# A change to a kernel

A Trainium2 kernel in raw Bass. Each change is traced through the code before it is run; then its result is given, and at the end why.

## The inputs

From the reference program:

~~~python
kernel_name = 'mk_gnn_preln_d4_gnn_r8_5c6352'
~~~

The reference program's inputs, by name, type and shape:

~~~text
x: float32 [3750, 256]
src: int32 [63750]
dst: int32 [63750]
edge_attr_64: float32 [63750, 64]
edge_type_8: int32 [63750]
L0_gnn_conv_weights: float32 [8, 4, 256, 64]
L0_gnn_attn_l: float32 [8, 4, 64]
L0_gnn_attn_r: float32 [8, 4, 64]
L0_gnn_h_bias: float32 [256]
L1_gnn_W: float32 [256, 10]
L1_gnn_bias: float32 [10]
L1_gnn_cluster_emb: float32 [10, 256]
L2_gnn_eps: float32 []
L2_gnn_ee_w1: float32 [64, 256]
L2_gnn_ee_b1: float32 [256]
L2_gnn_ee_w2: float32 [256, 256]
L2_gnn_ee_b2: float32 [256]
L2_gnn_w1: float32 [256, 1024]
L2_gnn_b1: float32 [1024]
L2_gnn_g1: float32 [1024]
L2_gnn_be1: float32 [1024]
L2_gnn_w2: float32 [1024, 1024]
L2_gnn_b2: float32 [1024]
L2_gnn_g2: float32 [1024]
L2_gnn_be2: float32 [1024]
L2_gnn_w3: float32 [1024, 256]
L2_gnn_b3: float32 [256]
L2_gnn_bn_g: float32 [256]
L2_gnn_bn_b: float32 [256]
L3_gnn_gamma: float32 [256]
L3_gnn_beta: float32 [256]
L3_gnn_W_l: float32 [256, 256]
L3_gnn_b_l: float32 [256]
L3_gnn_W_r: float32 [256, 256]
~~~

## The kernel

This version passes the check below. Parts that the changes do not touch are left out, as marked.

~~~python
from contextlib import ExitStack
import concourse.bass as bass
from concourse import mybir
P = 128
F32 = mybir.dt.float32
BF16 = mybir.dt.bfloat16
I32 = mybir.dt.int32
ALU = mybir.AluOpType
ACT = mybir.ActivationFunctionType
AX = mybir.AxisListType.X
DVE = mybir.EngineType.DVE
PE = mybir.EngineType.PE
BIG = 1e30
LN_EPS = 1e-5
class Steps:
    def __init__(self, eng, sem):
        self.eng, self.sem, self.n, self.u, self.per = eng, sem, 0, None, 0
    def __call__(self, ins):
        self.n += 1
        ins.then_inc(self.sem, 1)
        self.eng.wait_ge(self.sem, self.n if self.u is None else self.u * self.per + self.n)
    def enter(self, u, per):
        self.u, self.per, self.first = u, per, self.n
    def leave(self, trips):
        assert self.n - self.first == self.per, (self.n - self.first, self.per)
        self.n, self.u = self.first + trips * self.per, None
def gnn(nc, x, src, dst, edge_attr, edge_type, conv_w, attn_l, attn_r, h_bias, gcn_w, gcn_b, cluster,
# ... lines 28 to 42 left out
    T = LB * LT
    IT = T // 10
    IL = IT // 2
# ... lines 46 to 48 left out
    assert D == 2 * P and R * D == 2048 and NT % 2 == 0 and AW >= N + P and T * P >= E and EFULL == T - 2
    RW = D + H
    NB = 20
    NS = T // NB
    HB_ = H * NB
    assert NS * NB == T and R * RW * 2 + 4096 <= 8256
# ... lines 55 to 58 left out
    TR = T - 1
# ... lines 60 to 63 left out
    rel_d = nc.dram_tensor("rel_d", (T * P,), BF16).ap()
    key_d = nc.dram_tensor("key_d", (T * P,), F32).ap()
    xb_d = nc.dram_tensor("xb_d", (NPAD, D), F32).ap()
    with ExitStack() as ctx:
# ... lines 68 to 74 left out
        SL = sb("SL", [P, 10, D])
# ... lines 76 to 82 left out
        VAL = sb("VAL", [P, T], BF16)
        IDENT = sb("IDENT", [P, P])
        IOTA = sb("IOTA", [P, P])
        IOTP = sb("IOTP", [P, 2])
# ... lines 87 to 111 left out
        HSF = HS.rearrange("p a n -> p (a n)")
        XF = X[:, :, :].rearrange("p t n -> p (t n)")
        SLF = SL[:, :, :].rearrange("p a n -> p (a n)")
# ... lines 115 to 122 left out
        DI, SI, TI = (SLF[0:LT, 512 * i:512 * i + 512].bitcast(I32) for i in range(3))
        DF, SF = (SLF[0:LT, 1536 + 512 * i:2048 + 512 * i] for i in range(2))
        RELF = SLF[0:LT, 0:512]
        TM = HSF[:, 0:T * R].rearrange("p (t r) -> p t r", r=R)
        OHT = HSF[:, 4000:5280].bitcast(BF16).rearrange("p (h q e) -> p h q e", h=2, q=2)
        ELS = HSF[:, 6560:6560 + NT * RH].rearrange("p (t r) -> p t r", r=RH)
        CONT = SLF[0:HB_, 0:1614].bitcast(BF16)[:, 0:NS * (P + 1)].rearrange("p (b e) -> p b e", b=NS)
        HB = SLF[:, 1664:1664 + D]
        EXT = SLF[:, 1920:1920 + 2 * NB * (H + 1)].rearrange("p (i k c) -> p i k c", i=2, k=NB)
        SEL = SLF[0:HB_, 2120:2504].rearrange("p (c n) -> p c n", c=3)
        ET = XF[:, 0:HB_]
        FS, MX, GX = (XF[0:HB_, 128 + P * i:256 + P * i] for i in range(3))
        ARG, EXS = XF[0:HB_, 512:513 + P], XF[0:HB_, 704:705 + P]
        SFR, SBR, KF4, KB4 = (XF[0:1, 896 + 128 * i:896 + 128 * i + H * (NB + 1)] for i in range(4))
        CFB = XF[0:1, 1408:1408 + 2 * HB_].rearrange("o (i n) -> o i n", i=2)
        FOLLOWS, FOLLOWED, JOINS = (XF[0:1, 1600 + 264 * i:1864 + 264 * i].bitcast(BF16)[:, 0:NS * (NB + 1)]
# ... lines 139 to 147 stand in the diff
        KEY, MULT = XF[:, 2560:2560 + T], XF[:, 3060:3060 + T]
        KEYT = HSF[0:LT, 6816:7328]
        SAME = XF[:, 3560:3688].bitcast(BF16).rearrange("p (i n) -> p i n", i=2)
        BROW = OHB[0:1, 320:320 + T]
# ... lines 152 to 158 stand in the diff
        ERB = SA[:, 3200:3200 + (NT + 1) * 3 * RH // 2].bitcast(BF16)
        AW_ = SA[:, 3072:3200].rearrange("p (c n) -> p c n", c=2)
        JR, WR, KR, LR = (BG[0:1, 512 * i:512 * i + T + 1] for i in range(4))
        HTR = BG[:, 15360:15872].rearrange("p (i c n) -> p i c n", i=2, c=2)
        HT1 = BG[:, 0:NT * D].rearrange("p (i c n) -> p i c n", i=NT, c=2)
        CSR = AL[:, D:2 * D].rearrange("p (c n) -> p c n", c=2)
        OH = OHB[:, :].rearrange("p (k n) -> p k n", k=10)
        EA = [XF[:, 3688 + 256 * i:3944 + 256 * i].rearrange("p (k n) -> p k n", k=4) for i in range(3)]
        EAT = [XF[0:ED + 1, 4456 + 512 * i:4968 + 512 * i].rearrange("p (k n) -> p k n", k=4) for i in range(2)]
        HM = [XF[:, 5480 + 1024 * i:6504 + 1024 * i].rearrange("p (k n) -> p k n", k=4) for i in range(2)]
        FIRST = BG[0:LT, 3584:3584 + LB * NPAD // 2].bitcast(BF16).rearrange("p (b n) -> p b n", b=LB)
        OWN, OWNR = (BG[0:LT, 11264 + LB * K * i:11264 + LB * K * (i + 1)].rearrange("p (b k) -> p b k", b=LB)
# ... lines 171 to 181 left out
        W2S = BG[:, 4864:13056].rearrange("p (c n) -> p c n", c=KH)
        W3S = BG[:, 13056:15104].rearrange("p (c n) -> p c n", c=KH)
        STRS = [SLF[0:K, 0:20 * P], BG[0:K, 10240:10240 + 10 * P]]
        ZR = AL[:, :].rearrange("p (i n) -> p i n", i=2)
        H1T = SLF[:, 0:2048].rearrange("p (i c n) -> p i c n", i=2, c=KH)
        HIN = OHB[:, 0:512].rearrange("p (i c n) -> p i c n", i=2, c=2)
        H2R = OHB[:, 512:1024].rearrange("p (i n) -> p i n", i=2)
        WRAW = AG[:, 1, 0:1024].rearrange("p (w o n) -> p w o n", w=2, o=2)
        WLR = AG[:, 1, 1024:2048].rearrange("p (w c n) -> p w c n", w=2, c=2)
        BLR = AG[:, 1, 2048:2304]
        GMR, BTR = BG[:, 15104:15360], OHB[:, 1024:1280]
        HR = SLF[:, 2048:2560].rearrange("p (i n) -> p i n", i=2)
# ... lines 194 to 201 stand in the diff
        VBK = OHB[0:K3, 0:512]
        REST = OHB[:, :].rearrange("p (t n) -> p t n", t=5)
        SPLIT3 = BG[:, 2048:13568].bitcast(BF16).rearrange("p (t a n) -> p t a n", t=NT, a=3)
        def slots(*places):
            return [v[:, o:o + 512].bitcast(BF16) for v, o in places]
        AR = [slots(*((BG, 512 * k) for k in range(7))),
              slots(*((AL, 512 * k) for k in range(4)), *((BG, 13568 + 512 * k) for k in range(3))),
              slots(*((SUMS[:, 2, :], 2304 + 512 * k) for k in range(2)), *((AL, 512 * k) for k in range(4)),
                    (SUMS[:, 2, :], 3328))]
        NR = 7
        GROUPS = [(1024 * g, min(1024, 512 + N - 1024 * g)) for g in range(-(-AD // 1024))]
        S = {}
        def s(name):
            if name not in S:
                S[name] = sem(name)
            return S[name]
        PSF = PS[:, :, :].rearrange("p a n -> p (a n)")
        SUM_AT = [PSF[:, 1024 * i + P:1024 * i + 6 * P] for i in range(3)]
        KEY_AT = [PSF[:, 1024 * i:1024 * i + P] for i in range(3)]
# ... lines 221 to 245 left out
        def mine(eng, ins, name, value):
            ins.then_inc(s(name), 1)
            eng.wait_ge(s(name), value)
        def pairs(eng, step=None, per=0):
            assert NJ % 3 == 0
            first = step.n if step else 0
            with eng.Fori(0, NJ // 3) as w:
                for b in range(3):
                    if step:
                        step.enter(3 * w + b, per)
                    yield 3 * w + b
                    if step:
                        assert step.n - first == per
# ... lines 259 to 264 stand in the diff
            return ap.broadcast_to(shape)
        def rows(d, t):
            return d[bass.ds(t * P, P), :]
        block = ctx.enter_context(nc.Block())
        @block.sync
        def _(sp):
            def load(dst_ap, src_ap, name):
                sp.dma_start(dst_ap, src_ap).then_inc(s(name), 16)
            def row(ap, n):
                return ap.partition_broadcast(n)
            sp.wait_ge(s("edge_pads"), 4)
            for a, t in ((dst, DI), (src, SI), (edge_type, TI)):
# ... lines 277 to 289 left out
            sp.wait_ge(s("x_tail_zero"), 1)
# ... lines 291 to 296 left out
            with nc.allow_non_contiguous_dma(reason="small weight columns"):
# ... lines 298 to 302 left out
                load(GB[:, :], row(gcn_b, P), "small_in")
                load(B2C, ee_b2.rearrange("(c p) -> p c", p=P), "small_in")
                load(B1C, ee_b1.rearrange("(c p) -> p c", p=P), "small_in")
                load(SC2, eps.partition_broadcast(P), "small_in")
                for c in range(2):
                    load(ZR[:, 0, c * K:(c + 1) * K], cluster.rearrange("k (c p) -> c p k", p=P)[c], "small_in")
                for i, a in enumerate((g1, be1, g2, be2)):
                    load(COL8[:, i, :], a.rearrange("(c p) -> p c", p=P), "small_in")
            sp.wait_ge(s("dve_mark"), DVE_MARKS["relq_ready"])
            load(rel_d.rearrange("(b t e) -> t b e", b=LB, e=P), RELQ.rearrange("t (b e) -> t b e", b=LB), "rel_out")
            load(key_d.rearrange("(b t e) -> t b e", b=LB, e=P), KEYT.rearrange("t (b e) -> t b e", b=LB), "key_out")
            sp.wait_ge(s("n0_tp"), NT)
# ... lines 315 to 325 stand in the diff
                    sp.wait_ge(s("ea_used"), v - 2)
                n = min(4, EFULL - 4 * v)
                load(EA[v % 3][:, 0:n, :], edge_attr[4 * v * P:(4 * v + n) * P, :].rearrange("(k p) f -> p k f", p=P),
                     f"ea_in{v % 3}")
                if n < 4:
                    load(EA[v % 3][0:ETAIL, n, :], edge_attr[EFULL * P:E, :], f"ea_in{v % 3}")
            def x_back(t0, t1, name):
                load(X[:, t0:t1, :], xb_d[t0 * P:t1 * P, :].rearrange("(t p) d -> p t d", p=P), name)
            sp.wait_ge(s("ex_ps"), NS)
            x_back(0, SOFT_TILES, "x_back0")
            sp.wait_ge(s("dve_mark"), DVE_MARKS["loop_done"])
            x_back(SOFT_TILES, NT, "x_back1")
            def adjacency(p, g, t):
                n, (c0, w) = adj(p, g, t), GROUPS[g]
                if n >= NR:
                    sp.wait_ge(s("a_used"), n - NR + 1)
# ... lines 342 to 348 left out
            for k in range(4):
                sp.wait_ge(a_set[k], 16 * len(range(k, TR, 4)))
            sp.wait_ge(s("dve_mark"), DVE_MARKS["y_ready"])
            adjacency_from(0, 0, every)
            adjacency_from(1, 0, NR)
            sp.wait_ge(s("a_used"), every)
            load(W1S, w1.rearrange("(c p) n -> p c n", p=P), "mlp_in")
            for q in range(NT // 5):
                adjacency_from(1, max(NR, 5 * q - 5), 5 * q)
                sp.wait_ge(s("n2_hr"), 5 * q + 5)
# ... lines 359 to 372 left out
            for c, used in ((5, 24), (6, 26), (7, 29)):
                sp.wait_ge(s("a_used"), 2 * every - NT + used)
                w2_rows(c)
            sp.wait_ge(s("a_used"), 2 * every)
            sp.wait_ge(s("mlp_in"), 16)
            load(W3S, w3.rearrange("(c p) n -> p c n", p=P), "mlp_in")
            for i in range(2):
                sp.wait_ge(s(f"h2_out{i}"), 16 * 3)
            for j in pairs(sp):
                for i in range(2):
                    sp.wait_ge(s(f"h2r_free{i}"), j + 1)
                    load(H2R[:, i, :], rows(h2_d, 2 * j + i), f"h2r_in{i}")
# ... lines 385 to 387 left out
            assert {adj(2, 0, t) % NR for t in range(3)} == {0, 1, NR - 1}
            adjacency_from(2, 0, 3)
            for i in range(2):
                sp.wait_ge(s(f"m_y{i}"), NJ)
            adjacency_from(2, 3, every)
            for q in range(NT // 5):
                sp.wait_ge(s("o_ready"), 5 * q + 5)
# ... lines 395 to 397 left out
            sp.wait_ge(s("out"), 16 * (NT // 5 + 1))
            for i in range(2):
                sp.wait_ge(s(f"stage_out{i}"), 16 * NJ)
        @block.gpsimd
        def _(pool):
# ... lines 403 to 408 left out
            pool.iota(IOTP[:, :], pattern=[[P, 2]], base=0, channel_multiplier=1,
# ... lines 410 to 414 left out
            for t in range(NT):
                pool.dma_start(rows(a_d, t).rearrange("p (a n) -> p a n", a=2),
                               bc(ZRO.unsqueeze(1), [P, 2, AD // 2])).then_inc(s("a_zero"), 16)
# ... lines 418 to 426 left out
            def scatter(t):
                pool.indirect_dma_start(
                    a_d.rearrange("n (w o) -> (n w) o", o=1), bass.IndirectOffsetOnAxis(ap=IDXS[:, t:t + 1], axis=0),
                    VAL[:, t:t + 1], None,
                ).then_inc(a_set[t % 4], 16)
            def gather(t):
                if t >= 3 * NB:
                    pool.wait_ge(s("agg_ps"), t - 3 * NB + 1 + 20)
                pool.indirect_dma_start(
                    RING[:, t // NB % 3, t % NB, :], None, feat_d.rearrange("n (r d) -> (n r) d", r=R),
                    bass.IndirectOffsetOnAxis(ap=IDXST[:, t:t + 1], axis=0),
                ).then_inc(rows_in[t // NB % 3], 16)
            pool.wait_ge(s("x_biased"), 1)
# ... lines 440 to 458 stand in the diff
        def _(act):
            step = Steps(act, s("act_steps"))
            def rstd(l):
                act.wait_ge(s("norm_stats"), l + 1)
                act.activation(RS[:, :], MV[:, :, 1], ACT.Sqrt, bias=EPSC[:, 0:1]).then_inc(s("norm_sqrt"), 1)
                act.wait_ge(s("norm_scale"), l + 1)
            def norm_row(l, t):
                act.activation(ring(t), X[:, t, :], ACT.Relu, scale=RS[:, t:t + 1],
                               bias=NBI[:, t:t + 1]).then_inc(s(f"n{l}_hr"), 1)
            rstd(0)
            for t in range(NT):
                if t >= 10:
# ... lines 471 to 475 left out
            for t in range(NT):
# ... lines 477 to 487 left out
                act.dma_start(rows(feat_d, t), STAGE[:, i, :, :].rearrange("p r n -> p (r n)")).then_inc(s(f"stage_out{i}"), 16)
# ... lines 489 to 491 left out
            act.activation(SUMS[:, :, :].rearrange("p a n -> p (a n)"), bc(EPSC[:, 0:1], [P, 5 * AW]), ACT.Copy,
# ... lines 493 to 545 left out
            for g in range(NG):
                v = slice(GT * g, GT * (g + 1))
# ... lines 548 to 575 left out
            for q in range(NT // 5):
                v = slice(5 * q, 5 * q + 5)
# ... lines 578 to 608 left out
            def rows_first(p):
                act.wait_ge(s("l3_d"), 7 * p + 2)
                for i in range(2):
                    xt = X[:, bass.ds(2 * p + i, 1), :].rearrange("p a d -> p (a d)")
# ... lines 613 to 620 left out
            def rows_part(p, a):
                act.wait_ge(s("l3_d"), 7 * p + 5 + a)
                act.activation(PART[a][:, bass.ds(2 * p * D, 2 * D)], HR[:, :, :].rearrange("p i n -> p (i n)"),
# ... lines 624 to 629 left out
            def dense_pair(j, more, behind):
# ... lines 631 to 642 left out
                if more:
# ... lines 644 to 646 left out
                if more:
# ... lines 648 to 652 left out
            with act.Fori(0, NJ - 2) as w:
# ... lines 654 to 670 left out
        def _(pe):
            def turn(out_ap, in_ap, k):
                return pe.transpose(out_ap, in_ap, IDENT[0:k, 0:k])
            pe.sem_inc(s("agg_ps"), 20)
            pe.wait_ge(s("const_ready"), 3)
            pe.wait_ge(s("dve_mark"), DVE_MARKS["prep_ready"])
            for bank, a in enumerate((RELF, SF, STF, TF)):
                for b in range(LB):
                    last = turn(PS[:, bank, b * LT:(b + 1) * LT], a[:, b * P:(b + 1) * P], LT)
            for bank, q in ((4, 0), (5, 2)):
                for b in range(LB):
                    last = turn(PS[0:1, bank, b * LT:(b + 1) * LT], QC[:, q, b:b + 1], LT)
            for bank, e in ((6, 0), (7, P - 1)):
                for b in range(LB):
                    last = turn(PS[0:1, bank, b * LT:(b + 1) * LT], DF[:, b * P + e:b * P + e + 1], LT)
            last.then_inc(s("prep_t"), 1)
            pe.wait_ge(s("prep_used"), 1)
            def turn_ring(l, t):
# ... lines 689 to 692 left out
                turn(PS[:, bank, 0:P], ring(t)[:, 0:P], P)
                turn(PS[:, bank, P:D], ring(t)[:, P:D], P).then_inc(s(f"n{l}_tp"), 1)
# ... lines 695 to 702 left out
                        last = pe.matmul(PS[:, 4 + v // 8, (v % 8) * 2 * RH:(v % 8 + 1) * 2 * RH],
                                         HT[:, c, v * P:(v + 1) * P], AW_[:, c, :], start=(c == 0), stop=(c == 1))
                    if v % 8 == 7 or v == NT - 1:
                        last.then_inc(s("elr_ps"), 1)
            pe.wait_ge(s("elr_done"), 2 * 4)
            for c in range(2):
                last = pe.matmul(PS[:, 6, 0:K], CSR[:, c, :], GW[:, c, :], start=(c == 0), stop=(c == 1))
            last.then_inc(s("pe_mark"), 1)
            def table_part(t, q):
                pe.wait_ge(s("tab_free"), 4 * t + q + 1)
                for c in range(2):
                    last = pe.matmul(PS[:, 4 + q, :], HT[:, c, t * P:(t + 1) * P], WALL[:, c, q * 512:(q + 1) * 512],
# ... lines 715 to 721 stand in the diff
                    q = qs[5 * h + k]
                    pe.matmul(o, OHT[:, h, 0, k * P:(k + 1) * P], ERB[:, bass.ds(q, 3 * RH)], start=True, stop=False)
                    last = pe.matmul(o, OHT[:, h, 1, k * P:(k + 1) * P], ERB[:, bass.ds(q + 3 * RH, 3 * RH)],
                                     start=False, stop=True)
                last.then_inc(s("er_ps"), 1)
            pe.wait_ge(s("dve_mark"), DVE_MARKS["base_row"])
            pe.matmul(PS[:, 3, 0:T], ONES[0:1, :], BROW, start=True, stop=True).then_inc(s("pe_mark"), 1)
            halves = 0
            for n in range(4 * NT):
                table_part(n // 4, n % 4)
                if halves * 4 * NT <= n * 2 * IT:
                    u, h = halves // 2, halves % 2
# ... lines 734 to 739 left out
            assert halves == 2 * IT
            def soft_turn(b):
                pe.wait_ge(s("e_in"), b + 1)
                turn(PS_E, ET, P).then_inc(s("e_ps"), 1)
# ... lines 744 to 750 left out
            def soft_carry(b):
                pe.wait_ge(s("carry"), b + 1)
                for i in range(2):
                    last = turn(PS_CARRY[:, i:i + 1], CFB[:, i, :], 1)
                last.then_inc(s("carry_ps"), 1)
            def soft_back(b):
                pe.wait_ge(s("e_exp"), b + 1)
                turn(PS_EX, EXS[:, 0:P], HB_)
                pe.matmul(PS_RESC[:, 0:1], SEL[:, 0, :], EXS[:, P:P + 1], start=True, stop=False)
                pe.matmul(PS_RESC[:, 0:1], IDENT[0:1, :], ONES[0:1, 0:1], start=False, stop=True)
                for c in range(1, 3):
                    last = pe.matmul(PS_RESC[:, c:c + 1], SEL[:, c, :], EXS[:, P:P + 1], start=True, stop=True)
                last.then_inc(s("ex_ps"), 1)
# ... lines 764 to 771 stand in the diff
                pe.matmul(at[0:H + 1, 0:P], EXT[:, b % 2, k, :], OH[:, k % 10, :], start=True, stop=True)
                for c in range(2):
                    last = pe.matmul(at[:, (c + 1) * P:(c + 2) * P], RING[:, b % 3, k, c * P:(c + 1) * P],
                                     OH[:, k % 10, :], start=True, stop=True)
                last.then_inc(s("agg_ps"), 1)
            pe.wait_ge(s("sel_ready"), 1)
            def net_turn(v):
                pe.wait_ge(s(f"ea_in{v % 3}"), 16 * (v // 3 + 1) + (16 if v == NE - 1 else 0))
                if v == 1:
                    pe.wait_ge(s("ea_t"), 2)
                if v >= 2:
                    pe.wait_ge(s("hid_ready"), 2 * (v - 1) + 1)
                for k in range(2):
                    last = turn(EDGE_TURN[:, k * P:(k + 1) * P],
# ... lines 786 to 796 left out
            def hidden_sum(n):
# ... lines 798 to 802 left out
                pe.wait_ge(s("added"), n + 8)
# ... lines 804 to 838 left out
            def weight_sums():
                pe.wait_ge(s("added"), T + 10)
                for t in range(NT):
                    last = turn(PS_DEN[:, (H + 1) * t:(H + 1) * (t + 1)], SUMS[0:H + 1, 0, t * P:(t + 1) * P], H + 1)
                last.then_inc(s("pe_mark"), 1)
            def sums_turn(t):
                if t >= 2:
                    pe.wait_ge(s("f0_done"), t - 1)
                for c in range(2):
                    last = turn(PS_SUMS1[t % 2][:, c * P:(c + 1) * P], SUMS[:, c + 1, t * P:(t + 1) * P], P)
                last.then_inc(s("f0_tp"), 1)
            def row_turn(t):
# ... lines 851 to 853 left out
                for c in range(2):
                    last = turn(PS_ROW1[t % 2][:, c * P:(c + 1) * P], ring(t)[:, c * P:(c + 1) * P], P)
# ... lines 856 to 882 left out
            def cluster_turn(t):
                return turn(PS[:, 4 + t // 15, t % 15 * K3:(t % 15 + 1) * K3], ACC[0:K3, 1, t * P:(t + 1) * P], K3)
            pe.wait_ge(s("ys_ready"), 1)
            turned = 0
            for g, (c0, w) in enumerate(GROUPS):
                if g >= 2:
                    pe.wait_ge(s("d_free"), g - 1)
                if g == 2:
                    pe.wait_ge(s("deg_sb"), 8)
                    for b in range(LB):
                        last = turn(PS[0:LT, 7, b * K3:(b + 1) * K3], VBK[:, b * LT:(b + 1) * LT], K3)
# ... lines 894 to 909 left out
                while g >= 2 and (turned + 1) * P <= GROUPS[g - 1][0] - 512:
# ... lines 911 to 918 left out
            for q in range(NQ + 1):
                if q < NQ:
                    if q >= 4:
                        pe.wait_ge(s("g1_st"), q - 3)
                    for t in range(4 * q, min(4 * q + 4, NT)):
                        last = turn(PS[0:K, q % 4, (t % 4) * P:(t % 4 + 1) * P], Z[:, t, :], P)
# ... lines 925 to 947 left out
            def edge_part(i, j):
                for f in range(2):
                    for c in range(2):
                        last = pe.matmul(PS[:, 2 * i, f * P:(f + 1) * P], EW2[:, c, f * P:(f + 1) * P],
                                         HS[:, c, bass.ds((2 * j + i) * P, P)], start=(c == 0), stop=(c == 1))
# ... lines 953 to 972 left out
            def turn_hidden(i, j, l):
# ... lines 974 to 976 left out
                for c in range(KH):
                    last = turn(PS[:, 4 + 2 * i + c // 4, (c % 4) * P:(c % 4 + 1) * P], ZR[:, i, c * P:(c + 1) * P], P)
                last.then_inc(s(f"m_t{i}"), 1)
            def dense_pair(j, more):
# ... lines 981 to 986 left out
                if more:
# ... lines 988 to 990 left out
                if more:
# ... lines 992 to 994 left out
                if more:
# ... lines 996 to 1003 left out
            with pe.Fori(0, NJ - 1) as j:
# ... lines 1005 to 1007 left out
            for w in range(2):
                pe.wait_ge(s("m_out1"), NJ + 1)
                for c in range(2):
                    for o in range(2):
                        last = turn(PS[:, 6 + w, (2 * c + o) * P:(2 * c + o + 1) * P], WRAW[:, w, o, c * P:(c + 1) * P], P)
# ... lines 1013 to 1061 left out
        def _(dve):
            step = Steps(dve, s("dve_steps"))
            tt, ts, stt, cp = dve.tensor_tensor, dve.tensor_scalar, dve.scalar_tensor_tensor, dve.tensor_copy
# ... lines 1065 to 1072 left out
            step(cp(DF, DI))
            step(cp(SF, SI))
            step(cp(TF, TI))
            step(stt(out=STF, in0=SF, scalar=float(R), in1=TF, op0=ALU.mult, op1=ALU.add))
            step(ts(QC[:, 0, :], v3(DF)[:, :, 0], float(N), None, ALU.min))
            step(cp(QI[:, 0, :], QC[:, 0, :]))
            step(ts(QI[:, 1, :], QI[:, 0, :], 7, 7, ALU.logical_shift_right, ALU.logical_shift_left))
            step(cp(QC[:, 1, :], QI[:, 1, :]))
            step(ts(QC[:, 2, :], QC[:, 1, :], 3.0 * RH / P, None, ALU.mult))
            step(tt(v3(RELF), v3(DF), bc(QC[:, 0, :].unsqueeze(2), [LT, LB, P]), ALU.subtract))
            step(stt(out=KEYT, in0=SF, scalar=4096.0, in1=RELF, op0=ALU.mult, op1=ALU.add))
            tt(v3(RELQ), v3(DF), bc(QC[:, 1, :].unsqueeze(2), [LT, LB, P]), ALU.subtract).then_inc(s("dve_mark"), 1)
# ... lines 1085 to 1087 left out
            cp(IDXST[:, :], PS[:, 2, 0:T]).then_inc(s("idx_ready"), 1)
            cp(IDXS[:, :], PS[:, 1, 0:T]).then_inc(s("idx_ready"), 1)
            step(cp(DREL[:, 0:T], PS[:, 0, 0:T]))
            step(cp(DREL[:, T:T + 5], PS[:, 0, 0:5]))
            step(cp(BASE[:, :], PS[0:1, 4, 0:T]))
            step(cp(QR, PS[0:1, 5, 0:T]))
            mine(dve, tt(TM, bc(PS[:, 3, 0:T].unsqueeze(2), [P, T, R]), bc(IOTA[:, 0:R].unsqueeze(1), [P, T, R]),
                         ALU.is_equal), "prep_used", 1)
            b20 = lambda a: a.rearrange("o (b k) -> o b k", k=NB)
            step(cp(LR[:, 0:T], PS[0:1, 7, 0:T]))
            step(dve.memset(JR, 0.0))
            step(tt(JR[:, 1:T], PS[0:1, 6, 1:T], LR[:, 0:T - 1], ALU.is_equal))
            step(tt(WR[:, 0:T], PS[0:1, 6, 0:T], LR[:, 0:T], ALU.is_equal))
            for row, first, to in ((KFR, 0, 1), (KBR, 1, 0)):
                step(tt(KR[:, 0:T], WR[:, 0:T], JR[:, first:first + T], ALU.mult))
                step(dve.memset(row, -BIG))
                step(ts(row[:, :, to:to + NB], b20(KR[:, 0:T]), BIG, -BIG, ALU.mult, ALU.add))
            step(ts(JNR[:, :, 0:NB], b20(JR[:, 0:T]), BIG, -BIG, ALU.mult, ALU.add))
            step(ts(JNR[:, :, NB], b20(JR[:, 1:T + 1])[:, :, NB - 1], BIG, -BIG, ALU.mult, ALU.add))
# ... lines 1107 to 1137 left out
            cp(CSR, bc(CSUM.unsqueeze(2), [P, 2, P])).then_inc(s("dve_mark"), 1)
            def take_turned(l, t):
                dve.wait_ge(s(f"n{l}_tp"), t + 1)
                cp(HT[:, :, t * P:(t + 1) * P], PS[:, t % 4, 0:D].rearrange("p (c n) -> p c n", c=2))\
# ... lines 1142 to 1146 left out
            for q in range(4):
# ... lines 1148 to 1150 left out
                cp(ELS[:, 8 * q:8 * q + n, :], v[:, :, 0, :]).then_inc(s("elr_done"), 1)
                cp(ER.rearrange("p (t r) -> p t r", r=RH)[:, 8 * q:8 * q + n, :], v[:, :, 1, :])\
# ... lines 1153 to 1155 left out
            cp(CW[:, :], PS[:, 6, 0:K]).then_inc(s("tab_free"), 4)
            er3 = ERB.rearrange("p (t a r) -> p t a r", a=3, r=RH)
            er1 = ER.rearrange("p (t r) -> p t r", r=RH)
            step(dve.memset(er3[:, NT:NT + 1, :, :], 0.0))
            for a in range(3):
                step(cp(er3[:, 0:NT, a, :], er1))
                if a < 2:
                    step(tt(er1, er1, er3[:, 0:NT, a, :], ALU.subtract))
            dve.engine_nop().then_inc(s("dve_mark"), 1)
            cp(BROW, BASE[:, :]).then_inc(s("dve_mark"), 1)
            step(stt(out=KEY0, in0=IDXS[:, :], scalar=4096.0, in1=DREL[:, 0:T], op0=ALU.mult, op1=ALU.add))
            dve.wait_ge(s("zero_ready"), 1)
            dve.wait_ge(s("pe_mark"), PE_MARKS["base_ps"])
            step(tt(MULT0, PS[:, 3, 0:T], DREL[:, 0:T], ALU.add))
            step(ts(MULT0, MULT0, float(N), 512.0, ALU.min, ALU.add))
            step(tt(TCOL, TCOL, MULT0, ALU.subtract))
# ... lines 1172 to 1216 stand in the diff
                step(cp(to, row))
            for i in range(2):
                step(dve.memset(EAT[i][ED:ED + 1, :, :], 1.0))
            dve.wait_ge(s("dst_in"), 16 * 3 * H)
            step(dve.memset(CONT, 0.0))
            step(tt(CONT[:, :, 1:P], D80[:, :, 1:P], D80[:, :, 0:P - 1], ALU.is_equal))
            ts(CONT, CONT, BIG, -BIG, ALU.mult, ALU.add).then_inc(s("cont_ready"), 1)
            dve.wait_ge(s("cont_ready"), 1)
            dve.wait_ge(s("tab_free"), 4 * NT + 4)
            for i in range(3):
                step(dve.memset(SUM_AT[i][:, 0:P], 0.0))
            step(dve.memset(PS[0:1, 7, 256:256 + 2 * H * (NB + 1)], -BIG))
            dve.sem_inc(s("dve_mark"), 2)
            h3 = lambda a: a.rearrange("o (h k) -> o h k", h=H)
            def soft_in(b):
# ... lines 1232 to 1235 left out
                step(cp(h3(KF4), bc(FOLLOWS[:, b:b + 1, :], [1, H, NB + 1])))
                step(cp(h3(KB4), bc(FOLLOWED[:, b:b + 1, :], [1, H, NB + 1])))
# ... lines 1238 to 1245 left out
            def soft_rows(b):
                dve.wait_ge(s("ends_ps"), b + 1)
                if b > 0:
                    step(cp(h3(PS_LAST)[:, :, 0:1], h3(SFR)[:, :, NB:NB + 1]))
                step(dve.tensor_tensor_scan(SFR, KF4, PS_LAST, -BIG, ALU.add, ALU.max))
                step(dve.tensor_tensor_scan(SBR[:, ::-1], KB4[:, ::-1], PS_FIRST[:, ::-1], -BIG, ALU.add, ALU.max))
                step(tt(h3(CFB[:, 0, :]), h3(SFR)[:, :, 0:NB], bc(JOINS[:, b:b + 1, 0:NB], [1, H, NB]), ALU.add))
                tt(h3(CFB[:, 1, :]), h3(SBR)[:, :, 1:NB + 1], bc(JOINS[:, b:b + 1, 1:NB + 1], [1, H, NB]),
# ... lines 1254 to 1262 left out
            def gat_one_hot(n):
                k = slice(5 * (n % 2), 5 * (n % 2) + 5)
                mine(dve, tt(OH[:, k, :], bc(IOTA[:, :].unsqueeze(1), [P, 5, P]),
                             bc(DREL[:, 5 * n:5 * n + 5].unsqueeze(2), [P, 5, P]), ALU.is_equal), "oh_ready", n + 1)
# ... lines 1267 to 1270 left out
            dve.sem_inc(s("added"), 10)
            SOFT_DVE = {3: soft_in, 5: soft_local, 8: soft_rows, 11: soft_shift}
            for b in range(NS):
                _, base = nc.values_load_multi_w_load_instructions(
                    BASE[:, NB * b:NB * (b + 1)], engines=[DVE], min_val=0, max_val=N,
                    skip_runtime_bounds_check_because="clamped to N when it was computed")
                for k in range(NB):
                    n = NB * b + k
                    if k % 10 == 0:
                        gat_one_hot(n // 5 + 1)
                    if b > 0 and k == 0:
                        dve.wait_ge(s("ex_ps"), b + 1)
# ... lines 1283 to 1306 stand in the diff
                    BASE[:, first:first + n], engines=[DVE], min_val=0, max_val=N,
                    skip_runtime_bounds_check_because="clamped to N when it was computed")
                return base
            def first_one_hot(b, q):
                return stt(out=FIRST[:, b, 5 * q * P:5 * (q + 1) * P].rearrange("p (t n) -> p t n", t=5),
                    in0=bc(IOTA[0:LT, :].unsqueeze(1), [LT, 5, P]), scalar=QC[:, 0, b:b + 1],
                    in1=bc(TILE0[:, 5 * q:5 * q + 5].unsqueeze(2), [LT, 5, P]), op0=ALU.subtract, op1=ALU.is_equal)
            def attention_weights():
                dve.wait_ge(s("pe_mark"), PE_MARKS["f0_den"])
                den = PS_DEN.rearrange("p (t c) -> p t c", t=NT)
                step(ts(RDN, den[:, :, 1:H + 1], 1e-30, None, ALU.max))
                cp(DG[:, :], den[:, :, 0]).then_inc(s("dve_mark"), 1)
                step(dve.reciprocal(RDN, RDN))
            def attention_out(t):
                dve.wait_ge(s("f0_tp"), t + 1)
                for h in range(H):
                    o = slice(h * DH, (h + 1) * DH)
# ... lines 1324 to 1332 left out
            def group_scale(g):
                v = slice(GT * g, GT * (g + 1))
# ... lines 1335 to 1341 left out
            def home():
                step(ts(TILE0, IOTA[0:LT, 0:NT], -float(P), None, ALU.mult))
# ... lines 1344 to 1364 left out
            def logits_out():
                dve.wait_ge(s("pe_mark"), PE_MARKS["n1_ps"])
                step(tt(Y, PS_LOGIT.rearrange("p (t k) -> p t k", k=K), bc(CW[:, :].unsqueeze(1), [P, NT, K]), ALU.add))
                tt(Y, Y, bc(DG[:, :].unsqueeze(2), [P, NT, K]), ALU.mult).then_inc(s("dve_mark"), 1)
                dve.wait_ge(s("dve_mark"), DVE_MARKS["y_ready"])
                step(tt(CB2, PS_CB2, B2C, ALU.add))
                step(ts(SC2, SC2, 2.0, None, ALU.add))
            def cluster_sums():
                for g, (c0, w) in enumerate(GROUPS):
                    dve.wait_ge(s("a_used"), adj(0, g, NT - 1) + 1)
                    v = PS[0:K3, 2 * (g % 2):2 * (g % 2) + 2, :].rearrange("p a n -> p (a n)")
                    if g == 0:
                        step(cp(VBK, v[:, 0:512]))
                    o = 512 if g == 0 else 0
                    cp(ACC[0:K3, 1, c0 + o - 512:c0 + w - 512], v[:, o:w]).then_inc(s("d_free"), 1)
                    if g == 1:
# ... lines 1381 to 1383 left out
                        for a in range(3):
                            step(cp(OWN3[:, :, a, :], OWNR if a else OWN))
# ... lines 1386 to 1388 left out
            def neighbours(p, into, held, banks, ahead=None, beside=None):
                for g, (c0, w) in enumerate(GROUPS):
# ... lines 1391 to 1394 left out
                    if g == 0:
                        step(cp(held, v[:, :, 0:512]))
# ... lines 1397 to 1400 left out
                    for n in range(GR * g, min(GR * (g + 1), TR)):
# ... lines 1402 to 1405 left out
                        a = into[:, :, bass.ds(base[n % 10], 1)]
# ... lines 1407 to 1410 left out
            for a in range(3):
                step(cp(YS[:, :, a, :], Y if a == 0 else Z))
# ... lines 1413 to 1427 left out
            step(tt(Z, Z, bc(DG[:, :].unsqueeze(2), [P, NT, K]), ALU.mult))
            step(tt(Z, Z, bc(GB[:, :].unsqueeze(1), [P, NT, K]), ALU.add))
            step(dve.tensor_reduce(ZM, Z, AX, ALU.max))
            tt(Z, Z, bc(ZM.unsqueeze(2), [P, NT, K]), ALU.subtract).then_inc(s("dve_mark"), 1)
# ... lines 1432 to 1434 left out
            tt(Z, Z, bc(ZM.unsqueeze(2), [P, NT, K]), ALU.mult).then_inc(s("dve_mark"), 1)
# ... lines 1436 to 1445 left out
            def split_rest(k, part, rows_in, high):
                dve.wait_ge(s("split"), 3 * k + part)
                mine(dve, tt(REST, rows_in if part == 1 else REST, high, ALU.subtract), "rest", 2 * k + part)
            for q in range(NT // 5):
                k = 5 * q % 10
                split_rest(q, 1, SL[:, k:k + 5, :], SPLIT3[:, 5 * q:5 * q + 5, 0, :])
                for t in range(5 * q, 5 * q + 5):
# ... lines 1453 to 1455 left out
                    for c in range(2):
                        last = ts(AG[:, c, t * P:(t + 1) * P], PS[:, 4 + t % 4, c * P:(c + 1) * P], SC2, CB2[:, c:c + 1],
# ... lines 1458 to 1466 left out
            cp(IDENTB, IDENT[:, :])
            dve.wait_ge(s("mlp_bias"), 16 * 7)
            for i in range(2):
                dve.sem_inc(s(f"m_out{i}"), 1)
                dve.sem_inc(s(f"h2r_free{i}"), 1)
# ... lines 1472 to 1476 left out
            def dense_in(i, j):
                dve.wait_ge(s(f"m_ee{i}"), j + 1)
                mine(dve, tt(HIN[:, i, :, :], AG[:, :, bass.ds((2 * j + i) * P, P)],
                             PS[:, 2 * i, 0:D].rearrange("p (c n) -> p c n", c=2), ALU.add), f"m_hin{i}", j + 1)
            def hidden_stats(i, j, l):
# ... lines 1482 to 1488 left out
                mine(dve, dve.bn_aggr(SM[:, i, 0:2], STAT[:, i, 0:12]), f"m_var{i}", n)
                mine(dve, scalars(SM, i, f"m_sqrt{i}", n), f"m_scale{i}", n)
            def dense_out(i, j):
# ... lines 1492 to 1494 left out
                mine(dve, tt(yr, PS[:, 4 + 2 * i, 0:D], B3R, ALU.add), f"m_out{i}", j + 2)
                mine(dve, tt(yr, yr, H2R[:, i, :], ALU.add), f"h2r_free{i}", j + 2)
# ... lines 1497 to 1499 left out
                mine(dve, dve.bn_aggr(YM[:, i, 0:2], STAT[:, i, 0:6]), f"y_var{i}", j + 1)
                step(scalars(YM, i, f"y_sqrt{i}", j + 1))
                step(ts(yr, yr, YM[:, i, 3:4], YM[:, i, 4:5], ALU.mult, ALU.add))
                step(tt(yr, yr, GNR, ALU.mult))
                step(tt(yr, yr, BNR, ALU.add))
                xt = X[:, bass.ds(2 * j + i, 1), :].rearrange("p a d -> p (a d)")
                step(stt(out=xt, in0=yr, scalar=0.0, in1=xt, op0=ALU.max, op1=ALU.add))
            def mean_factor(j):
                a = SUMS[:, 0:1, bass.ds(2 * j * P, 2 * P)]
                step(ts(a, a, 1.0, None, ALU.max))
                dve.nop(nofuse=True)
                step(dve.reciprocal(a, a))
            def rows_stats(p, l):
                if l:
                    dve.wait_ge(s("l3_a"), 7 * p + 2)
                for i in range(2):
                    of = HR[:, i, :] if l else X[:, bass.ds(2 * p + i, 1), :].rearrange("p a d -> p (a d)")
# ... lines 1517 to 1523 left out
            def rows_scale(p, l):
                v = slice(2 * l, 2 * l + 2)
# ... lines 1526 to 1530 left out
            def rows_affine(p):
                dve.wait_ge(s("l3_a"), 7 * p + 4)
                step(tt(HR, HR, bc(GMR.unsqueeze(1), [P, 2, D]), ALU.mult))
                step(tt(HR, HR, bc(BTR.unsqueeze(1), [P, 2, D]), ALU.add))
                ts(HR, HR, 0.0, None, ALU.max).then_inc(s("l3_d"), 1)
            def rows_rest(p, a):
                dve.wait_ge(s("l3_a"), 7 * p + 5 + a)
                h = HR[:, :, :].rearrange("p i n -> p (i n)")
                tt(h, h, PART[a][:, bass.ds(2 * p * D, 2 * D)], ALU.subtract).then_inc(s("l3_d"), 1)
# ... lines 1540 to 1544 left out
            def dense_pair(j, more, behind):
# ... lines 1546 to 1553 left out
                if more:
# ... lines 1555 to 1558 left out
                if more:
# ... lines 1560 to 1567 left out
            with dve.Fori(0, NJ - 2) as w:
                step.enter(w, 4 * 3 + 2 * 7 + 2 + 6)
                dense_pair(w + 1, True, True)
                step.leave(NJ - 2)
# ... lines 1572 to 1577 left out
            step(tt(X[:, :, :], X[:, :, :], bc(BLR.unsqueeze(1), [P, NT, D]), ALU.add))
# ... lines 1579 to 1582 left out
            def mean_of(q):
                v = slice(5 * q * P, 5 * (q + 1) * P)
                tt(SG[:, :, v], SG[:, :, v], bc(SUMS[:, 0:1, v], [P, 2, 5 * P]), ALU.mult).then_inc(s("o_mean"), 1)
# ... lines 1586 to 1588 left out
            assert GROUPS[-1][0] - 512 >= (NT // 5 - 1) * 5 * P and 3 * GR >= TR
# ... lines 1590 to 1618 left out
~~~

## The check

Each version is built for the chip and then run in the instruction-level simulator with its race detector on. The run must end, and the outputs must be finite and agree with the reference within bounds. A version can fail by a data race, a semaphore race, a deadlock, NaN or inf, wrong values, a read of memory that it has not written, or a refusal by the build. The simulator fills memory that was never written with NaN and refuses most reads of bytes that still belong to an earlier tile.

## Change 1, to the kernel above

~~~diff
--- before.py
+++ after.py
@@ -139,9 +139,10 @@
                                     .rearrange("o (b k) -> o b k", b=NS) for i in range(3))
         SOFT_TILES = 10
         RDN = OHB[:, 1024:1024 + NT * H].rearrange("p (t h) -> p t h", h=H)
-        SOON = 2 * IT
+        CT = 5
+        SOON = CT * IT
+        CB = 13
         LEAD = 85
-        LAST = T - NB
         NG = 3
         GT = NT // NG
         HOME_LAG = GT + 3
@@ -152,7 +153,7 @@
         RING = BG[:, 0:3 * NB * RW].rearrange("p (i k n) -> p i k n", i=3, k=NB)
         HT = BG[:, 0:2 * NPAD].rearrange("p (c n) -> p c n", c=2)
         SA = BG[:, 2 * NPAD:15872]
-        RB = SA[:, 6144:6784].bitcast(BF16).rearrange("p (h e) -> p h e", h=2)
+        RB = [v.bitcast(BF16).rearrange("p (h e) -> p h e", h=2) for v in (SA[:, 6144:6784], SA[:, 7296:7936])]
         QR = SA[0:1, 6784:6784 + T].bitcast(I32)
         TMP = OHB[:, 0:10 * RH].rearrange("p (h n) -> p h n", h=2)
         ER = SA[:, 2048:2048 + NT * RH]
@@ -194,8 +195,8 @@
         PART = [HS[:, 0, 0:NPAD].bitcast(BF16), HS[:, 1, 0:NPAD].bitcast(BF16), AG[:, 0, 0:NPAD].bitcast(BF16)]
         ZRO = SA[:, 0:AD // 4].bitcast(BF16)
         KEY0, TCOL, MULT0 = SA[:, 1088:1088 + T], SA[:, 4688:4688 + T], SA[:, 5188:5188 + T]
-        KEYR = SLF[:, 0:2 * P].rearrange("p (i n) -> p i n", i=2)
-        SAME0 = SLF[:, 2 * P:3 * P].bitcast(BF16).rearrange("p (i n) -> p i n", i=2)
+        KEYR = SLF[:, 0:2 * CT * P].rearrange("p (i k n) -> p i k n", i=2, k=CT)
+        SAME0 = SLF[:, 2 * CT * P:2 * CT * P + P].bitcast(BF16).rearrange("p (i n) -> p i n", i=2)
         IDENTB = IOTA[:, 0:P // 2].bitcast(BF16)
         SG = BG[:, 0:2 * NPAD].rearrange("p (c n) -> p c n", c=2)
         VB = OHB[:, 0:1024].rearrange("p (c n) -> p c n", c=2)
@@ -259,6 +260,11 @@
                         step.n = first
             if step:
                 step.n, step.u = first + NJ * per, None
+        def counted_at(n):
+            b, k = n // NB, n % NB
+            c = SOON + CB * b + k * CB // NB
+            new = (k + 1) * CB // NB > k * CB // NB
+            return c if new and c < T else None
         def ring(t):
             return SL[:, t % 10, :]
         def bc(ap, shape):
@@ -315,11 +321,16 @@
             load(HB, row(h_bias, P), "hb_in")
             sp.wait_ge(s("rel_out"), 16)
             sp.wait_ge(s("key_out"), 16)
-            with sp.Fori(0, IT) as u:
-                for h in range(2):
-                    sp.wait_ge(s("oht_ready"), 2 * u + h + 1)
-                    load(RB[:, h, :], rel_d[bass.ds((10 * u + 5 * h) * P, 5 * P)].partition_broadcast(P), f"rb_in{h}")
-                    load(KEYR[:, h, :], key_d[bass.ds((2 * u + h) * P, P)].partition_broadcast(P), f"key_in{h}")
+            with sp.Fori(0, IT // 2) as w:
+                for b in range(2):
+                    u = 2 * w + b
+                    for h in range(2):
+                        sp.wait_ge(s("oht_ready"), 2 * u + h + 1)
+                        load(RB[b][:, h, :], rel_d[bass.ds((10 * u + 5 * h) * P, 5 * P)].partition_broadcast(P),
+                             f"rows{b}_in{h}")
+                    sp.wait_ge(s("val_ready"), u + 1)
+                    load(KEYR[:, b, :, :].rearrange("p k n -> p (k n)"),
+                         key_d[bass.ds(CT * u * P, CT * P)].partition_broadcast(P), f"rows{b}_in1")
             sp.wait_ge(s("x_out"), 16)
             for v in range(NE):
                 if v >= 3:
@@ -440,19 +451,22 @@
             pool.dma_start(xb_d.rearrange("(t p) d -> p t d", p=P), X[:, :, :]).then_inc(s("x_out"), 16)
             pool.wait_ge(s("a_zero"), 16 * NT)
             for t in range(SOON):
-                if t % 2 == 0:
-                    pool.wait_ge(s("val_ready"), t // 2 + 1)
+                if t % CT == 0:
+                    pool.wait_ge(s("val_ready"), t // CT + 3)
                 scatter(t)
             pool.wait_ge(s("dve_mark"), DVE_MARKS["er_all"])
             pool.wait_ge(s("idx_ready"), 2)
             for i in range(2):
                 pool.wait_ge(s(f"stage_out{i}"), 16 * NJ)
-            for t in range(T + LEAD):
-                if t < T:
-                    gather(t)
-                if SOON <= t - LEAD < TR:
-                    pool.wait_ge(s("val_batch"), (t - LEAD) // NB - SOON // NB + 1)
-                    scatter(t - LEAD)
+            counted = SOON
+            for t in range(T):
+                gather(t)
+                while counted < TR and counted - SOON < (t - LEAD) * CB // NB:
+                    if (counted - SOON) % CB == 0:
+                        pool.wait_ge(s("val_batch"), (counted - SOON) // CB + 1)
+                    scatter(counted)
+                    counted += 1
+            assert counted == TR
             pool.wait_ge(s("l3_d"), 7 * (NJ - 1) + 1)
             pool.memset(SG, 0.0).then_inc(s("acc_zero"), 1)
         @block.scalar
@@ -715,7 +729,7 @@
                                      start=(c == 0), stop=(c == 1))
                 last.then_inc(s("tab_ps"), 1)
             def er_half(u, h, qs):
-                pe.wait_ge(s("oht_ready"), 2 * u + h + 3)
+                pe.wait_ge(s("oht_ready"), 2 * u + h + 5)
                 pe.wait_ge(s("er_done"), 2 * u + h + 1)
                 for k in range(5):
                     o = PS[:, h, k * 3 * RH:(k + 1) * 3 * RH]
@@ -764,8 +778,9 @@
             def gat_sum(b, k):
                 n = NB * b + k
                 at = SUM_AT[n % 3]
-                if n >= SOON:
-                    turn(KEY_AT[n % 3], bc(KEY[:, n:n + 1], [P, P]), P)
+                c = counted_at(n)
+                if c is not None:
+                    turn(KEY_AT[n % 3], bc(KEY[:, c:c + 1], [P, P]), P)
                 if k == 0:
                     pe.wait_ge(s("ex_sb"), b + 1)
                 pe.wait_ge(s("msg_ready"), n + 1)
@@ -1172,45 +1187,54 @@
             step(stt(out=TCOL, in0=DREL[:, 0:T], scalar=0.0, in1=TCOL, op0=ALU.is_equal, op1=ALU.mult))
             step(tt(MULT0, MULT0, TCOL, ALU.add))
             step(stt(out=IDXS[:, :], in0=IDXS[:, :], scalar=float(AD), in1=MULT0, op0=ALU.mult, op1=ALU.add))
-            dve.sem_inc(s("oht_ready"), 2)
+            dve.sem_inc(s("oht_ready"), 4)
             dve.sem_inc(s("er_done"), 2)
-            def dst_one_hot(u, h):
-                dve.wait_ge(s(f"key_in{h}"), 16 * (u + 1))
-                n = bass.ds(2 * u + h, 1)
-                ts(SAME0[:, h, :], KEYR[:, h, :], KEY0[:, n], 0.0, ALU.is_equal, ALU.add, accum_out=MULT0[:, n])
-                dve.wait_ge(s(f"rb_in{h}"), 16 * (u + 1))
-                ts(OHT[:, h, 0, :], RB[:, h, :], IOTP[:, 0:1], None, ALU.is_equal)
-                mine(dve, ts(OHT[:, h, 1, :], RB[:, h, :], IOTP[:, 1:2], None, ALU.is_equal), "oht_ready", 2 * u + h + 3)
-            def er_step(u, more):
+            dve.sem_inc(s("val_ready"), 2)
+            def dst_one_hot(u, h, b, v):
+                dve.wait_ge(s(f"rows{b}_in{h}"), 16 * (1 + h) * (v + 1))
+                ts(OHT[:, h, 0, :], RB[b][:, h, :], IOTP[:, 0:1], None, ALU.is_equal)
+                mine(dve, ts(OHT[:, h, 1, :], RB[b][:, h, :], IOTP[:, 1:2], None, ALU.is_equal), "oht_ready", 2 * u + h + 5)
+            def counts(u, b):
+                for k in range(CT):
+                    n = bass.ds(CT * u + k, 1)
+                    last = ts(SAME0[:, k % 2, :], KEYR[:, b, k, :], KEY0[:, n], 0.0, ALU.is_equal, ALU.add,
+                              accum_out=MULT0[:, n])
+                step(last)
+            def values(u):
+                v = bass.ds(CT * u, CT)
+                cp(VAL[:, v], MULT0[:, v]).then_inc(s("val_ready"), 1)
+            def er_step(u, following=None):
                 for h in range(2):
                     dve.wait_ge(s("er_ps"), 2 * u + h + 1)
                     mine(dve, dve.tensor_reduce(
                         TMP[:, h, :].rearrange("p (k c) -> p k c", k=5),
                         PS[:, h, 0:15 * RH].rearrange("p (k a c) -> p k c a", k=5, a=3), AX, ALU.add),
                         "er_done", 2 * u + h + 3)
-                    if more:
-                        dst_one_hot(u + 1, h)
+                    if following:
+                        dst_one_hot(u + 1, h, *following)
                 tm = TMP.rearrange("p h (k c) -> p (h k c)", c=RH)
                 step(tt(tm.rearrange("p (k h) -> p k h", h=H), tm.rearrange("p (k h) -> p k h", h=H),
                         bc(TM[:, bass.ds(10 * u, 10), :].rearrange("p k r -> p (k r)").unsqueeze(2), [P, 10 * R, H]),
                         ALU.mult))
                 step(dve.tensor_reduce(AL[:, bass.ds(10 * u * H, 10 * H)].rearrange("p (k h) -> p k h", h=H),
                                        tm.rearrange("p (k r h) -> p k h r", k=10, h=H), AX, ALU.add))
-                if more:
+                if following:
+                    counts(u + 1, following[0])
                     values(u + 1)
-            def values(u):
-                cp(VAL[:, bass.ds(2 * u, 2)], MULT0[:, bass.ds(2 * u, 2)]).then_inc(s("val_ready"), 1)
             dve.wait_ge(s("n0_tp"), NT)
             dve.wait_ge(s("hb_in"), 16)
             tt(X[:, :, :], X[:, :, :], bc(HB.unsqueeze(1), [P, NT, D]), ALU.add).then_inc(s("x_biased"), 1)
             for h in range(2):
-                dst_one_hot(0, h)
+                dst_one_hot(0, h, 0, 0)
+            counts(0, 0)
             values(0)
-            with dve.Fori(0, IT - 1) as u:
-                step.enter(u, 2)
-                er_step(u, True)
-                step.leave(IT - 1)
-            er_step(IT - 1, False)
+            with dve.Fori(0, IT // 2 - 1) as w:
+                step.enter(w, 2 * 3)
+                er_step(2 * w, (1, w))
+                er_step(2 * w + 1, (0, w + 1))
+                step.leave(IT // 2 - 1)
+            er_step(IT - 2, (1, IT // 2 - 1))
+            er_step(IT - 1)
             dve.wait_ge(s("x_out"), 16)
             cp(KEY, KEY0).then_inc(s("dve_mark"), 1)
             for to, row in ((FOLLOWS, KFR), (FOLLOWED, KBR), (JOINS, JNR)):
@@ -1283,24 +1307,25 @@
                         dve.wait_ge(s("added"), n + 10)
                         c = SUMS[:, 0:3, bass.ds(base[0], 1)]
                         step(tt(c, c, PS_RESC.unsqueeze(2), ALU.mult))
-                        if n > SOON:
-                            cp(VAL[:, n - NB:n], MULT[:, n - NB:n]).then_inc(s("val_batch"), 1)
+                        if SOON + CB * (b - 1) < TR:
+                            v = slice(SOON + CB * (b - 1), min(SOON + CB * b, T))
+                            cp(VAL[:, v], MULT[:, v]).then_inc(s("val_batch"), 1)
                     if b + 1 < NS and k in SOFT_DVE:
                         SOFT_DVE[k](b + 1)
                     dve.wait_ge(s("agg_ps"), n + 21)
                     a = SUMS[:, :, bass.ds(base[k], P)]
                     add = tt(a, a, SUM_AT[n % 3].rearrange("p (a n) -> p a n", a=5), ALU.add)
                     add._wait_ge(s("added"), n + 10)
-                    if n < SOON:
+                    c = counted_at(n)
+                    if c is None:
                         add.then_inc(s("added"), 1)
                     else:
-                        ts(SAME[:, n % 2, :], KEY_AT[n % 3], KEY[:, n:n + 1], 0.0, ALU.is_equal, ALU.add,
-                           accum_out=MULT[:, n:n + 1]).then_inc(s("added"), 1)
+                        ts(SAME[:, n % 2, :], KEY_AT[n % 3], KEY[:, c:c + 1], 0.0, ALU.is_equal, ALU.add,
+                           accum_out=MULT[:, c:c + 1]).then_inc(s("added"), 1)
                     if k % 10 == 6 and n // 5 + 1 < T // 5:
                         gat_one_hot(n // 5 + 1)
             dve.wait_ge(s("added"), T + 10)
-            cp(VAL[:, T - NB:T], MULT[:, T - NB:T]).then_inc(s("val_batch"), 1)
-            dve.wait_ge(s("val_batch"), (T - SOON) // NB)
+            dve.wait_ge(s("val_batch"), -(-(TR - SOON) // CB))
             dve.sem_inc(s("dve_mark"), 1)
             def bases(first, n):
                 _, base = nc.values_load_multi_w_load_instructions(
~~~

### Trace

1. Hunks in order.
 - H1: `SOON` becomes `CT * IT`; `CT`=5 and `CB`=13 are added; `LAST` is removed.
 - H2: `RB` becomes two buffers, SA 6144:6784 and SA 7296:7936.
 - H3: `KEYR` grows to SLF 0:1280 and `SAME0` moves to SLF 1280:1408.
 - H4: `counted_at` is added.
 - H5: the SP row loop uses semaphores `rows{b}_in{h}` and `val_ready`.
 - H6: Pool scatter and gather pacing changes.
 - H7: the `er_half` threshold becomes +5.
 - H8: PE key turns are keyed by `c`.
 - H9: the DVE count and one-hot loop is rebuilt.
 - H10: the DVE main loop gets new `val_batch` slices.

2. Sizes. KEY and MULT are T wide at XF 2560:3060 and 3060:3560, so T=500 fits the layout. Then IT=50, NS=25, TR=499. NPAD=3840 fits NT=30, so SA spans BG 7680:15872 (8192 columns). SOON=250. `IT // 2`=25, so the pairing leaves no odd trip.

3. Does `RB[1]` hit something live? It is BG 14976:15616. QR ends at SA 7284, below 7296. RING covers BG 0:15600, but gathers start after `DVE_MARKS["er_all"]`, and the old RB also lay inside RING. HTR (BG 15360:15872) overlaps too. It also overlaps RING and sits beside the late-layer GMR, which points to a later use. Its uses are left out. The printed names give no collision.

4. Does the wider `KEYR` hit the row ring or HB? SP issues the loads after `sp.wait_ge(s("n0_tp"), NT)`, when PE has turned every ring row. HB is SLF 1664:1920 and SAME0 ends at 1408. CONT (0:1614) is memset by DVE after the count loop. DF and SF are on 1536:2560. The place of D80 is left out.

5. SP loop, first trips. `oht_ready` starts at 4 and `val_ready` at 2.
 - u=0 needs oht 1 and 2, val 1. u=1 needs 3 and 4, val 2. All pass at once, filling both buffers.
 - u=2, h=0 needs 5. That is the completion of `dst_one_hot(0,0)`, which read RB[0] half 0. h=1 needs 6, likewise.
 - KEYR[0] needs val 3, which `values(0)` gives after `step(last)` of `counts(0,0)`. All reads of KEYR[0] precede it.
 - Last trip, u=49: oht 99 and 100, val 50. These come from one-hots (47,0) and (47,1) and from values(47).

6. Can `rows{b}_in1`, shared by two DMAs, satisfy its wait early? DVE waits for 32(v+1), the whole total of both loads up to v. The next load on that semaphore waits for oht_ready 2u+6, reached only after DVE passed this wait and finished the h=1 one-hot. No later increment can fill in for a missing one. The full count means the data landed, as the Trainium skill's DMA page on 16-step increments states. `rows{b}_in0` is protected the same way by 2u+5.

7. DVE indices. `er_step(2w, (1, w))` prepares u=2w+1 in buffer 1, visit w. `er_step(2w+1, (0, w+1))` prepares 2w+2 in buffer 0. With `Fori(0, 24)` the last prepared is u=48; then `er_step(48, (1, 24))` prepares 49 and `er_step(49)` finishes. Steps per er_step: tt, reduce, counts, so 3, and `2 * 3` matches. `mine` values: the first one-hot takes 4 to 5 = 2·0+0+5. PE waits for the same value. OHT half h is rewritten only after `er_ps` 2u+h+1.

8. `counts` issues five `ts` with only the last stepped. Does k=2 rewrite SAME0[0] without a wait after k=0? Yes: a write after a write on one engine, with one DVE instruction between. Nobody reads SAME0. The skill describes the VectorE queue as strict FIFO, and its measured stale same-engine case vanishes with one intervening DVE op, though that case is a read after a write. Outputs go through one in-order pipe. MULT0 columns are distinct; `values` reads them after the fifth completes. The passing loop also lets the following `ts` signal for `add`, so a later completion covers an earlier one. The residual doubt is whether the detector objects to the scratch rewrite.

9. Pool's first part: t=0 waits for 3 (values(0)); t=125 waits for 28, given by values(25); t=245 waits for 52 = 2+50. Reachable, with no circular need, since the DVE er loop takes nothing from these scatters.

10. `counted_at`: over k=0..19, floor(13k/20) steps through 0..12, each taken as `new` once, k=19 giving 12. n=0 gives None, n=1 gives c=250, and b=19 gives 497, 498, 499 before `c < T` stops it. So 250..499 are each counted once.

11. `val_batch`: at b≥1, k=0, `SOON + CB * (b - 1) < TR` holds for b=1..20 (497<499), giving 20 increments. The final wait is ceil(249/13)=20. At b=20 the slice is 497:500, all written in block 19. The copy follows `wait_ge(s("added"), n + 10)`, so every earlier `ts` has completed.

12. Does Pool deadlock? Batch j waits at t=87+20j; that gather has itself waited for agg_ps 48+20j, i.e. sums through n=27+20j. The increment comes at DVE n=20j+20, behind the softmax of block j+1, which needs gathers only through 20j+39. No cycle. At t=499 the limit is 414·13//20=269, above 249, so `counted == TR` holds. The `a_set` totals remain range(k, TR, 4).

13. PE key turns now begin at n=1 instead of n=100. KEY_AT[i] is columns 0:128 of bank 2i and SUM_AT starts at column 128 of it. Is KEY written by then? `cp(KEY, KEY0)` precedes the soft work whose `e_in` PE needs for block 0, and n=0 has already waited on `ex_sb`. Is the bank free? The printed `pe.wait_ge(s("added"), n + 8)` means tile n-3 is done; its call site is left out, but the key turns at n≥100 sit in the same place. The sums use start=True, stop=True, so cleared bits harm nothing. DVE reads KEY_AT after agg_ps n+21, later than the turn in PE order.

14. DVE main loop: `add` waits for added n+10 every trip, so SAME and SUMS rewrites are ordered. Exactly one of `add` or `ts` increments per n. MULT and KEY sit above XF 2560, and x_back1 comes after `loop_done`, which follows the last wait.

15. Weighing: counts, thresholds and coverage all close. The riskiest new access is the reuse of KEYR and RB by DMA, closed by `sp.wait_ge(s("val_ready"), u + 1)` and the oht_ready wait. What remains is the unwaited SAME0 rewrite in `counts` and unseen tenants of the enlarged regions. The forecast is a pass, with a data race as the main alternative.

Verdict before the run: it passes the check (chance of passing: 79 in 100).

### Result

The version failed with a data race.

~~~text
RaceCondition: Single-core race (core 0)
WRITE(SL) without proper synchronization with prior op WRITE(SL) which is DVE instruction #172, but this WRITE is only synchronized with DVE instructions through #171.
Prior Instruction I-29822 : DVE TensorScalarPtr wait:S[oht_ready]>=6 out=[dt.bfloat16@SL_set+2560:[[5120, 128], [1, 128]], dt.float32@BG_set+12868:[[15872, 128], [1, 1]]] in=[dt.float32@SL_set:[[2560, 128], [1, 128]], dt.float32@BG_set+8768:[[15872, 128], [1, 1]], 0] op0=AluOpType.is_equal reverse0=False op1=AluOpType.add reverse1=False apply_transpose=False is_tensor_scalar_addr=False is_scalar_tensor_tensor=False is_tensor_tensor_scan=False negate_second_output=False 
Current Instruction I-29824 : DVE TensorScalarPtr out=[dt.bfloat16@SL_set+2560:[[5120, 128], [1, 128]], dt.float32@BG_set+12870:[[15872, 128], [1, 1]]] in=[dt.float32@SL_set+256:[[2560, 128], [1, 128]], dt.float32@BG_set+8770:[[15872, 128], [1, 1]], 0] op0=AluOpType.is_equal reverse0=False op1=AluOpType.add reverse1=False apply_transpose=False is_tensor_scalar_addr=False is_scalar_tensor_tensor=False is_tensor_tensor_scan=False negate_second_output=False 
~~~

## Trying a fix

Step 8 found it: WRITE(SL) against WRITE(SL) is `counts` at k=2 (I-29824, KEYR offset 256, MULT0 12870) rewriting the `SAME0` half of k=0 (I-29822, DVE #172), with waits covering only #171. Waits after k=1 and k=3 cure it without claiming more of SL.

~~~diff
--- before.py
+++ after.py
@@ -1200,4 +1200,6 @@
                     last = ts(SAME0[:, k % 2, :], KEYR[:, b, k, :], KEY0[:, n], 0.0, ALU.is_equal, ALU.add,
                               accum_out=MULT0[:, n])
+                    if k % 2 == 1:
+                        step(last)
                 step(last)
             def values(u):
@@ -1230,5 +1232,5 @@
             values(0)
             with dve.Fori(0, IT // 2 - 1) as w:
-                step.enter(w, 2 * 3)
+                step.enter(w, 2 * 5)
                 er_step(2 * w, (1, w))
                 er_step(2 * w + 1, (0, w + 1))
~~~

The wait after k=1 orders both halves before k=2 and k=3 rewrite them; the one after k=3 covers k=4, and the last covers the next call. Each `er_step` in the loop now takes two plus three steps, so `2 * 5` satisfies the assertion. No space is added. The main risk is a second fault hidden behind this early race, in the regrouped key turns or in left-out users of the enlarged buffers. Chance of passing: 82 in 100.

The patched version passed the check.

The pass confirms that the rewrite of `SAME0` lacked waits and that `2 * 5` matches the step count; the patched version was not run on a chip. The waits cure the reported conflict. They give up part of the change, the unbroken issue of five `ts` with one wait at the end. Stepping every `ts`, with `2 * 7`, would also order the writes. Neither hunk was tested alone.

## Why change 1 failed

The old code protected the scratch. Each `SAME0[:, h, :]` write was followed by a `mine` wait on `oht_ready` before that half was written again.

A chip would likely be unharmed (not run). No printed line reads SAME0, and the MULT0 columns are distinct, so the order in which the scratch writes land cannot change a result.

The trace in hindsight. Step 8 went wrong. It asked exactly the right question, "Does k=2 rewrite SAME0[0] without a wait after k=0?", and then closed it with "Outputs go through one in-order pipe". That treats issue order as proof that the first write is complete when the second issues. The stale-read measurement it borrowed concerns a read after a write and says nothing of what the race detector accepts.

Its analogy did not fit either. A `ts` that signals in place of `add` shows that one increment may cover earlier instructions once it is waited on. In the failing `counts` nothing is waited on between k=0 and k=2.

The code pointed the other way: the main loop puts `add._wait_ge(s("added"), n + 10)` before SAME is rewritten. Step 15 then ranked this certain overlap as a residual doubt.

Step 3 missed that GMR, BG 15104:15360, lies inside `RB[1]`, 14976:15616, and that the tail of W3S, BG 13056:15104, overlaps it too. The check reported no fault there, and the patched version passed with both buffers in place. The recounted semaphore, batch and coverage numbers hold.

To carry over. When a loop of DVE instructions drops its per-instruction waits and keeps one at the end, check every output, unread scratch beside `accum_out` included, for a slot reused before that wait. For the detector, a second DVE write to the same bytes needs a wait that covers the first or an explicit drain, though both are on the same engine.
